# A change to a kernel

A Trainium2 kernel in Tile. Each change is traced through the code before it is run; then its result is given, and at the end why.

## The inputs

The reference program's inputs, by name, type and shape:

~~~text
L0_attn_a_x: float32 [16, 512, 256]
L0_attn_a_Wq: float32 [256, 256]
L0_attn_a_bq: float32 [256]
L0_attn_a_Wk: float32 [256, 256]
L0_attn_a_bk: float32 [256]
L0_attn_a_Wv: float32 [256, 256]
L0_attn_a_bv: float32 [256]
L0_attn_a_Wo: float32 [256, 256]
L0_attn_a_bo: float32 [256]
L0_attn_b_Wqkv: float32 [256, 768]
L0_attn_b_Wout: float32 [256, 256]
L0_attn_b_bout: float32 [256]
L0_ffn_w_gate: int32 [768, 256]
L0_ffn_w_up: int32 [768, 256]
L0_ffn_w_down: int32 [256, 768]
~~~

## The kernel

This version passes the check below.

~~~python
from contextlib import ExitStack
import concourse.bass as bass
import concourse.tile as tile
from concourse import mybir
from concourse.masks import make_identity
from concourse._compat import with_exitstack
F32 = mybir.dt.float32
I32 = mybir.dt.int32
AF = mybir.ActivationFunctionType
ALU = mybir.AluOpType
AX = mybir.AxisListType
PSUM = bass.MemoryType.PSUM
P = 128
S = 512
D = 256
H = 16
DH = 16
FF = 768
NT = S // P
NC = D // P
NF = FF // P
HALF = 32
NG = 4
WIN = P + 2 * HALF
W = NG + WIN
KC = W // 2
STARTS = [min(max(P * t - HALF, 0), S - WIN) for t in range(NT)]
SCALE = 0.25
DEQUANT = 1.0 / 127.0
EPS = 1e-5
MASKED = -1.0e30
C_PAR = 0
C_HEAD = C_PAR + 2
C_PERM = C_HEAD + 8
C_COS = C_PERM + P
C_SIN = C_COS + S
C_MASK = C_SIN + S
C_ALL = C_MASK + NT * W
G_MASK = 0
G_DIAG = G_MASK + NT * W
G_SEL = G_DIAG + D
G_ALL = G_SEL + NG
U = 64
NU = S // U
KP = HALF + S + HALF
B_SLOTS = 150.0
SWAP = [i ^ 1 for i in range(32)]
@with_exitstack
def kernel_body(
    ctx: ExitStack,
    tc: tile.TileContext,
    x: bass.AP,
    wq: bass.AP,
    wk: bass.AP,
    wv: bass.AP,
    wo: bass.AP,
    bqk: bass.AP,
    bv: bass.AP,
    bo: bass.AP,
    wqkv: bass.AP,
    wout: bass.AP,
    bout: bass.AP,
    w_gate: bass.AP,
    w_up: bass.AP,
    w_down: bass.AP,
    c_all: bass.AP,
    c_glob: bass.AP,
    c_spread: bass.AP,
    out: bass.AP,
):
    nc = tc.nc
    B = x.shape[0]
    const = ctx.enter_context(tc.tile_pool(name="const", bufs=1))
    xpool = ctx.enter_context(tc.tile_pool(name="xpool", bufs=3))
    w1 = ctx.enter_context(tc.tile_pool(name="w1", bufs=1))
    w2 = ctx.enter_context(tc.tile_pool(name="w2", bufs=2))
    w3 = ctx.enter_context(tc.tile_pool(name="w3", bufs=3))
    ps_s = ctx.enter_context(tc.tile_pool(name="ps_s", bufs=1, space=PSUM))
    ps_y = ctx.enter_context(tc.tile_pool(name="ps_y", bufs=1, space=PSUM))
    ps_u = ctx.enter_context(tc.tile_pool(name="ps_u", bufs=3, space=PSUM))
    def load_x(b):
        t = xpool.tile([P, NT, D], F32, tag="x", name=f"x_{b}")
        nc.sync.dma_start(t, x[b].rearrange("(t p) d -> p t d", p=P))
        return t
    x_next = load_x(0)
    ident = const.tile([P, P], F32, tag="ident", name="ident")
    make_identity(nc, ident)
    masks = const.tile([P, C_PERM], F32, tag="masks", name="masks")
    nc.scalar.dma_start(masks, c_all[:, 0:C_PERM])
    perm = w1.tile([P, P], F32, tag="db", name="perm")
    nc.scalar.dma_start(perm, c_all[:, C_PERM : C_PERM + P])
    cos = const.tile([P, S], F32, tag="cos", name="cos")
    nc.scalar.dma_start(cos, c_all[:, C_COS : C_COS + S])
    sins = const.tile([P, S], F32, tag="sins", name="sins")
    nc.scalar.dma_start(sins, c_all[:, C_SIN : C_SIN + S])
    cglob = const.tile([H * NG, G_ALL - G_DIAG], F32, tag="cglob", name="cglob")
    nc.scalar.dma_start(cglob, c_glob[:, G_DIAG:G_ALL])
    par_mask = masks[:, C_PAR : C_PAR + 2]
    head_mask = masks[:, C_HEAD : C_HEAD + 8]
    g_diag = cglob[:, 0:D]
    g_sel = cglob[:, D : D + NG]
    def load_w(ap, name, n=NC):
        t = const.tile([P, n, ap.shape[1]], F32, tag=name, name=name)
        nc.sync.dma_start(t, ap.rearrange("(c p) e -> p c e", p=P))
        return t
    wq_sb = load_w(wq, "wq_sb")
    wk_sb = load_w(wk, "wk_sb")
    wv_sb = load_w(wv, "wv_sb")
    wo_sb = load_w(wo, "wo_sb")
    bqk_sb = const.tile([P, 2, NC], F32, tag="bqk_sb", name="bqk_sb")
    nc.scalar.dma_start(bqk_sb, bqk)
    bv_sb = const.tile([P, NC], F32, tag="bv_sb", name="bv_sb")
    nc.scalar.dma_start(bv_sb, bv.rearrange("(c p) -> p c", p=P))
    bias_sb = {}
    for name, ap in (("bo", bo), ("bout", bout)):
        t = const.tile([P, D], F32, tag=name, name=name)
        nc.scalar.dma_start(t, ap.partition_broadcast(P))
        bias_sb[name] = t
    sign = const.tile([P, 1], F32, tag="sign", name="sign")
    nc.vector.tensor_reduce(sign, perm, AX.X, ALU.add, negate=True)
    nc.vector.tensor_scalar(sins, sins, sign, None, ALU.mult)
    mask3 = const.tile([P, 3, P], F32, tag="mask3", name="mask3")
    nc.gpsimd.memset(mask3, 0.0)
    for i in range(2):
        rows = mask3[U * i : U * i + U]
        for low in (True, False):
            nc.gpsimd.affine_select(
                out=rows,
                in_=rows,
                pattern=[[0, 3], [1 if low else -1, P]],
                compare_op=ALU.is_ge,
                fill=MASKED,
                base=0 if low else 2 * HALF,
                channel_multiplier=-1 if low else 1,
            )
    nc.gpsimd.memset(mask3[0:U, 0, 0 : HALF + NG], MASKED)
    nc.gpsimd.memset(mask3[U:P, 2, P - HALF : P], MASKED)
    def dequant(ap, name, n, by):
        raw = w1.tile([P, n, ap.shape[1]], I32, tag="ht", name=f"raw_{name}")
        nc.sync.dma_start(raw, ap.rearrange("(c p) e -> p c e", p=P))
        t = const.tile([P, n, ap.shape[1]], F32, tag=name, name=name)
        nc.vector.tensor_scalar(t, raw, by, None, ALU.mult)
        return t
    wg_sb = dequant(w_gate, "wg_sb", NC, DEQUANT)
    wu_sb = dequant(w_up, "wu_sb", NC, DEQUANT)
    wd_sb = dequant(w_down, "wd_sb", NF, 0.5 * DEQUANT)
    wqkv_sb = load_w(wqkv, "wqkv_sb")
    wout_sb = load_w(wout, "wout_sb")
    neg_half = const.tile([P, NT], F32, tag="neg_half", name="neg_half")
    nc.gpsimd.memset(neg_half, -0.5)
    va = const.tile([P, NT, H // 2, 3, DH], F32, tag="va", name="va")
    vb = const.tile([P, NT, H // 2, 3, DH], F32, tag="vb", name="vb")
    vw = [const.tile([P, NT, H // 2, 3, DH], F32, tag=f"vw{i}", name=f"vw{i}") for i in range(2)]
    kp = const.tile([P, NC, KP], F32, tag="kp", name="kp")
    for t in (va, vb, *vw, kp):
        nc.gpsimd.memset(t, 0.0)
    ps = ps_u.tile([P, S], F32, tag="u", name="ps_bo")
    for kc in range(NC):
        nc.tensor.matmul(
            ps[:, :D],
            bv_sb[:, kc : kc + 1].to_broadcast([P, P]),
            wo_sb[:, kc, :],
            start=(kc == 0),
            stop=(kc == NC - 1),
        )
    nc.vector.tensor_tensor(bias_sb["bo"], bias_sb["bo"], ps[:, :D], ALU.add)
    def layernorm_t(xt, tag):
        stats = w2.tile([P, NT, 6], F32, tag="stats", name=f"stats_{tag}")
        mv = w2.tile([P, NT, 2], F32, tag="mv", name=f"mv_{tag}")
        for t in range(NT):
            nc.vector.bn_stats(stats[:, t, :], xt[:, t, :])
            nc.vector.bn_aggr(mv[:, t, :], stats[:, t, :])
        rstd = w2.tile([P, NT], F32, tag="rstd", name=f"rstd_{tag}")
        nc.gpsimd.tensor_scalar(rstd, mv[:, :, 1], EPS, None, ALU.add)
        nc.gpsimd.tensor_tensor(rstd, rstd, neg_half, ALU.pow)
        xn = w1.tile([P, NT, D], F32, tag="xn", name=f"xn_{tag}")
        for t in range(NT):
            nc.vector.tensor_scalar(
                xn[:, t, :],
                xt[:, t, :],
                mv[:, t, 0:1],
                rstd[:, t : t + 1],
                ALU.subtract,
                ALU.mult,
            )
        xnt = w2.tile([P, NC, S], F32, tag="xnt", name=f"xnt_{tag}")
        for c in range(NC):
            ps = ps_u.tile([P, S], F32, tag="u", name=f"lt_{tag}_{c}")
            for t in range(NT):
                nc.tensor.transpose(
                    ps[:, t * P : (t + 1) * P], xn[:, t, c * P : (c + 1) * P], ident
                )
            if c == 0:
                nc.vector.tensor_copy(xnt[:, c, :], ps)
            else:
                nc.scalar.copy(xnt[:, c, :], ps)
        return xnt
    def add_bias(xt, name):
        nc.gpsimd.tensor_tensor(
            xt, xt, bias_sb[name].unsqueeze(1).to_broadcast([P, NT, D]), ALU.add
        )
    def project_out(xt, t, y_of, w_sb, n, tag):
        po = ps_u.tile([P, S], F32, tag="u", name=f"po_{tag}_{t}")
        for c in range(n):
            nc.tensor.matmul(
                po[:, :D], y_of(c), w_sb[:, c, :], start=(c == 0), stop=(c == n - 1)
            )
        nc.vector.tensor_tensor(xt[:, t, :], xt[:, t, :], po[:, :D], ALU.add)
    def values(dst, xnt, w_sb, lo, tag):
        for t in range(NT):
            ps = ps_u.tile([P, S], F32, tag="u", name=f"psv_{tag}_{t}")
            for kc in range(NC):
                nc.tensor.matmul(
                    ps[:, :D],
                    xnt[:, kc, t * P : (t + 1) * P],
                    w_sb[:, kc, lo : lo + D],
                    start=(kc == 0),
                    stop=(kc == NC - 1),
                )
            src = ps[:, :D].rearrange("p (g two d) -> p g two d", two=2, d=DH)
            if t % 2:
                nc.vector.tensor_copy(dst[:, t, :, 0::2, :], src)
            else:
                nc.scalar.copy(dst[:, t, :, 0::2, :], src)
            yield 0.9
    def channels(xnt, w_sb, lo, tag):
        ps = ps_u.tile([P, S], F32, tag="u", name=f"psc_{tag}")
        for kc in range(NC):
            nc.tensor.matmul(
                ps, w_sb[:, kc, lo : lo + P], xnt[:, kc, :], start=(kc == 0), stop=(kc == NC - 1)
            )
        return ps
    def by_channel(rden, n, pool, tag):
        rdc = pool.tile([P, n, H, DH], F32, tag="xn" if n > 1 else "rdc", name=f"rdc_{tag}")
        nc.gpsimd.tensor_copy(rdc, rden.unsqueeze(3).to_broadcast([P, n, H, DH]))
        return rdc.rearrange("p n h d -> p n (h d)")
    def split_heads(dst, src, oc):
        for par in range(2):
            nc.vector.tensor_scalar(
                dst[:, par, oc, :], src, par_mask[:, par : par + 1], None, ALU.mult
            )
    def window_attention(b, xt):
        xnt = layernorm_t(xt, f"a{b}")
        add_bias(xt, "bo")
        yield 1.0
        q = [w3.tile([P, S], F32, tag="tmp", name=f"q_{b}_{oc}") for oc in range(NC)]
        qp = w1.tile([P, 2, NC, S], F32, tag="qa", name=f"qa_{b}")
        for oc in range(NC):
            ps = channels(xnt, wk_sb, oc * P, f"ka{b}_{oc}")
            nc.scalar.activation(
                kp[:, oc, HALF : HALF + S], ps, AF.Identity, bias=bqk_sb[:, 1, oc : oc + 1]
            )
            ps = channels(xnt, wq_sb, oc * P, f"qa{b}_{oc}")
            nc.scalar.activation(q[oc], ps, AF.Identity, bias=bqk_sb[:, 0, oc : oc + 1])
            split_heads(qp, q[oc], oc)
            yield 3.6
        yield from values(va, xnt, wv_sb, 0, f"a{b}")
        nc.sync.dma_start(vw[0][HALF:P], va[0 : P - HALF])
        nc.sync.dma_start(vw[0][0:HALF, 1:NT], va[P - HALF : P, 0 : NT - 1])
        nc.sync.dma_start(vw[1][0 : P - HALF], va[HALF:P])
        nc.sync.dma_start(vw[1][P - HALF : P, 0 : NT - 1], va[0:HALF, 1:NT])
        kg = w1.tile([P, NC, 8, NG], F32, tag="kg", name=f"kg_{b}")
        for oc in range(NC):
            nc.gpsimd.tensor_tensor(
                kg[:, oc],
                kp[:, oc, HALF : HALF + NG].unsqueeze(1).to_broadcast([P, 8, NG]),
                head_mask.unsqueeze(2).to_broadcast([P, 8, NG]),
                ALU.mult,
            )
        sgp = ps_u.tile([P, NT, H * NG], F32, tag="u", name=f"sgp_{b}")
        for t in range(NT):
            for oc in range(NC):
                nc.tensor.matmul(
                    sgp[:, t, oc * 32 : oc * 32 + 32],
                    q[oc][:, t * P : (t + 1) * P],
                    kg[:, oc],
                    start=True,
                    stop=True,
                )
        sg = w1.tile([P, NT, H, NG], F32, tag="sg", name=f"sg_{b}")
        nc.vector.tensor_copy(sg, sgp.rearrange("p t (h n) -> p t h n", n=NG))
        xg = w1.tile([P, NC, H, NG], F32, tag="xg", name=f"xg_{b}")
        nc.gpsimd.tensor_copy(xg, xnt[:, :, 0:NG].unsqueeze(2).to_broadcast([P, NC, H, NG]))
        vg_ps = ps_u.tile([P, S], F32, tag="u", name=f"vgp_{b}")
        for kc in range(NC):
            nc.tensor.matmul(
                vg_ps[: H * NG, :D],
                xg[:, kc],
                wv_sb[:, kc, :],
                start=(kc == 0),
                stop=(kc == NC - 1),
            )
        vg = w1.tile([H * NG, D], F32, tag="vg", name=f"vg_{b}")
        nc.vector.tensor_tensor(vg, vg_ps[: H * NG, :D], g_diag, ALU.mult)
        yield 1.5
        y_glob = global_queries(b, q)
        yield 3.0
        def scores(t):
            mask = mask3[:, 0 if t == 0 else 2 if t == NT - 1 else 1, :]
            sc = w2.tile([P, NC, 4, 2, P + NG], F32, tag="sc", name=f"sc_{b}_{t}")
            flat = sc.rearrange("p c j two w -> p (c j two) w")
            small = w2.tile([P, 2, H], F32, tag="small", name=f"sm_{b}_{t}")
            rden = w2.tile([P, 1, H], F32, tag="rden_a", name=f"rda_{b}_{t}")
            kept[t] = sc, flat, rden
            nc.vector.tensor_copy(flat[:, :, P:], sg[:, t])
            for jj in (0, 2):
                ps = [
                    ps_u.tile([P, NC, 2, P], F32, tag="u", name=f"sa_{b}_{t}_{jj + i}")
                    for i in range(2)
                ]
                for oc in range(NC):
                    for par in range(2):
                        for half in range(2):
                            for i in range(2):
                                rows = slice(32 * (jj + i), 32 * (jj + i) + 32)
                                u = 2 * t + half
                                nc.tensor.matmul(
                                    ps[i][U * half : U * half + U, oc, par, :],
                                    qp[rows, par, oc, u * U : (u + 1) * U],
                                    kp[rows, oc, u * U : u * U + P],
                                    start=True,
                                    stop=True,
                                )
                for i in range(2):
                    nc.vector.tensor_tensor(
                        sc[:, :, jj + i, :, 0:P],
                        ps[i],
                        mask.unsqueeze(1).unsqueeze(1).to_broadcast([P, NC, 2, P]),
                        ALU.add,
                    )
                for oc in range(NC):
                    part = sc[:, oc, jj : jj + 2].rearrange("p j two w -> p (j two) w")
                    hs = slice(8 * oc + 2 * jj, 8 * oc + 2 * jj + 4)
                    nc.vector.tensor_reduce(small[:, 0, hs], part, AX.X, ALU.max, negate=True)
                    nc.gpsimd.tensor_tensor(
                        part,
                        part,
                        small[:, 0, hs].unsqueeze(2).to_broadcast([P, 4, P + NG]),
                        ALU.add,
                    )
                    nc.scalar.activation(part, part, AF.Exp, scale=SCALE)
                    nc.vector.tensor_reduce(small[:, 1, hs], part, AX.X, ALU.add)
                yield 2.4
            nc.vector.reciprocal(rden[:, 0, :], small[:, 1, :])
        def weighted(t):
            sc, flat, rden = kept.pop(t)
            pg_ps = ps_u.tile([P, S], F32, tag="u", name=f"pgp_{b}_{t}")
            pq = w2.tile([P, H, NG], F32, tag="pq", name=f"pq_{b}_{t}")
            nc.gpsimd.tensor_copy(pq, flat[:, :, P:])
            nc.tensor.transpose(pg_ps[: H * NG, :P], pq.rearrange("p h n -> p (h n)"), ident)
            rdc = by_channel(rden, 1, w1, f"a{b}_{t}")
            for oc in range(NC):
                nc.tensor.transpose(
                    pg_ps[:, (1 + oc) * P : (2 + oc) * P],
                    rdc[:, 0, oc * P : (oc + 1) * P],
                    ident,
                )
            pg = w2.tile([P, 1 + NC, P], F32, tag="pg", name=f"pgs_{b}_{t}")
            nc.vector.tensor_copy(pg[: H * NG, 0, :], pg_ps[: H * NG, :P])
            nc.scalar.copy(pg[:, 1:, :], pg_ps[:, P : 3 * P])
            db = pg[:, 1:, :]
            parts = [(oc, par) for oc in range(NC) for par in range(2)]
            pts = []
            def turn(oc, par):
                ps = ps_u.tile([P, 4, P], F32, tag="u", name=f"tp_{b}_{t}_{oc}_{par}")
                for j in range(4):
                    nc.tensor.transpose(ps[:, j, :], sc[:, oc, j, par, 0:P], ident)
                pt = w3.tile([P, 4, P], F32, tag="pt", name=f"pt_{b}_{t}_{oc}_{par}")
                if par:
                    nc.vector.tensor_copy(pt, ps)
                else:
                    nc.scalar.copy(pt, ps)
                pts.append(pt)
            turn(*parts[0])
            yield 0.8
            y_ps = ps_u.tile([P, NC, P], F32, tag="u", name=f"ya_{b}_{t}")
            for n, (oc, par) in enumerate(parts):
                if n + 1 < len(parts):
                    turn(*parts[n + 1])
                if n == 0:
                    for c in range(NC):
                        nc.tensor.matmul(
                            y_ps[:, c, :],
                            vg[:, c * P : (c + 1) * P],
                            pg[: H * NG, 0, :],
                            start=(c == 0),
                            stop=False,
                            skip_group_check=True,
                        )
                for half in range(2):
                    for j in range(4):
                        nc.tensor.matmul(
                            y_ps[32 * j : 32 * j + 32, oc, U * half : U * half + U],
                            vw[half][:, t, 4 * oc + j, par : par + 2, :],
                            pts[n][:, j, U * half : U * half + U],
                            start=False,
                            stop=True,
                            skip_group_check=True,
                        )
                yield 1.1
            yt = w2.tile([P, NC, P], F32, tag="yta", name=f"yt_{b}_{t}")
            nc.vector.tensor_tensor(yt, y_ps, db, ALU.mult)
            if t == 0:
                nc.scalar.copy(yt[:, :, 0:NG], y_glob)
            kept[t] = yt
        def finish(t):
            yt = kept.pop(t)
            project_out(xt, t, lambda c: yt[:, c, :], wo_sb, NC, f"a{b}")
            yield 0.9
        kept = {}
        yield from scores(0)
        for t in range(NT):
            if t + 1 < NT:
                yield from scores(t + 1)
            yield from weighted(t)
            if t:
                yield from finish(t - 1)
        yield from finish(NT - 1)
    def global_queries(b, q):
        R = H * NG
        qg = w1.tile([P, NC, 8, NG], F32, tag="qg", name=f"qg_{b}")
        ps = ps_u.tile([P, S], F32, tag="u", name=f"gq_{b}")
        for oc in range(NC):
            nc.gpsimd.tensor_tensor(
                qg[:, oc],
                q[oc][:, 0:NG].unsqueeze(1).to_broadcast([P, 8, NG]),
                head_mask.unsqueeze(2).to_broadcast([P, 8, NG]),
                ALU.mult,
            )
            nc.tensor.matmul(
                ps[32 * oc : 32 * oc + 32, :],
                qg[:, oc],
                kp[:, oc, HALF : HALF + S],
                start=True,
                stop=True,
            )
        gp = w3.tile([R, S], F32, tag="tmp", name=f"gp_{b}")
        small = w1.tile([R, 4], F32, tag="gsmall", name=f"gsm_{b}")
        nc.vector.tensor_reduce(small[:, 0:1], ps[:R, :], AX.X, ALU.max)
        nc.vector.tensor_scalar(small[:, 1:2], small[:, 0:1], -SCALE, None, ALU.mult)
        nc.scalar.activation(
            gp, ps[:R, :], AF.Exp, bias=small[:, 1:2], scale=SCALE, accum_out=small[:, 2:3]
        )
        nc.vector.reciprocal(small[:, 3:4], small[:, 2:3])
        tp = ps_u.tile([P, NT, R], F32, tag="u", name=f"tg_{b}")
        for c in range(NT):
            nc.tensor.transpose(tp[:, c, :], gp[:, c * P : (c + 1) * P], ident[:R, :R])
        pg = w1.tile([P, NT, R], F32, tag="pgq", name=f"pgq_{b}")
        nc.scalar.copy(pg, tp)
        og = ps_u.tile([P, S], F32, tag="u", name=f"og_{b}")
        for c in range(NT):
            nc.tensor.matmul(
                og[:R, :D],
                pg[:, c, :],
                va[:, c, :, 0::2, :],
                start=(c == 0),
                stop=(c == NT - 1),
            )
        om = w1.tile([R, D], F32, tag="om", name=f"om_{b}")
        nc.vector.scalar_tensor_tensor(
            om, og[:R, :D], small[:, 3:4], g_diag, ALU.mult, ALU.mult
        )
        yp = ps_u.tile([P, NC, NG], F32, tag="u", name=f"yg_{b}")
        for oc in range(NC):
            nc.tensor.matmul(
                yp[:, oc, :], om[:, oc * P : (oc + 1) * P], g_sel, start=True, stop=True
            )
        yg = w1.tile([P, NC, NG], F32, tag="yg", name=f"ygs_{b}")
        nc.vector.tensor_copy(yg, yp)
        return yg
    def feed_forward(b, xt, tag):
        xnt = layernorm_t(xt, f"{tag}{b}")
        yield 1.0
        ht = w1.tile([P, NF, S], F32, tag="ht", name=f"ht_{tag}{b}")
        for f in range(NF):
            gate = channels(xnt, wg_sb, f * P, f"g{tag}{b}_{f}")
            up = channels(xnt, wu_sb, f * P, f"u{tag}{b}_{f}")
            th = w3.tile([P, S], F32, tag="tmp", name=f"th_{tag}{b}_{f}")
            nc.scalar.activation(th, gate, AF.Tanh, scale=0.5)
            nc.vector.scalar_tensor_tensor(th, th, 1.0, gate, ALU.add, ALU.mult)
            nc.vector.tensor_tensor(ht[:, f, :], th, up, ALU.mult)
            yield 3.5
        for t in range(NT):
            project_out(
                xt, t, lambda c: ht[:, c, t * P : (t + 1) * P], wd_sb, NF, f"{tag}{b}"
            )
            yield 2.6
    def rotary_attention(b, xt):
        xnt = layernorm_t(xt, f"b{b}")
        add_bias(xt, "bout")
        yield 2.0
        yield from values(vb, xnt, wqkv_sb, 2 * D, f"b{b}")
        def rotated(dst, src, tag):
            t1 = w3.tile([P, S], F32, tag="tmpb", name=f"t1_{tag}")
            nc.vector.stream_shuffle(t1, src, SWAP)
            nc.gpsimd.tensor_tensor(dst, src, cos, ALU.mult)
            nc.vector.tensor_tensor(t1, t1, sins, ALU.mult)
            nc.vector.tensor_tensor(dst, dst, t1, ALU.add)
        qp = w1.tile([P, 2, NC, S], F32, tag="qb", name=f"qb_{b}")
        qr = w1.tile([P, 2, NC, S], F32, tag="qr", name=f"qr_{b}")
        kt = w1.tile([P, NC, S], F32, tag="kt", name=f"kt_{b}")
        kr = w1.tile([P, NC, S], F32, tag="kr", name=f"kr_{b}")
        for oc in range(NC):
            qt = w3.tile([P, S], F32, tag="tmpb", name=f"qt_{b}_{oc}")
            qrt = w3.tile([P, S], F32, tag="tmpb", name=f"qrt_{b}_{oc}")
            ps = channels(xnt, wqkv_sb, oc * P, f"qb{b}_{oc}")
            nc.scalar.copy(qt, ps)
            ps = channels(xnt, wqkv_sb, D + oc * P, f"kb{b}_{oc}")
            nc.scalar.copy(kt[:, oc, :], ps)
            split_heads(qp, qt, oc)
            rotated(qrt, qt, f"q{b}_{oc}")
            split_heads(qr, qrt, oc)
            rotated(kr[:, oc, :], kt[:, oc, :], f"k{b}_{oc}")
            yield 6.0
        den = w1.tile([P, NT, H], F32, tag="den", name=f"den_{b}")
        for oc in range(NC):
            for par in range(2):
                for t in range(NT):
                    ps = ps_s.tile([P, 4, S], F32, tag="s", name=f"dn_{b}_{oc}_{par}_{t}")
                    for j in range(4):
                        rows = slice(32 * j, 32 * j + 32)
                        nc.tensor.matmul(
                            ps[:, j, :],
                            qp[rows, par, oc, t * P : (t + 1) * P],
                            kt[rows, oc, :],
                            start=True,
                            stop=True,
                        )
                    for j in range(4):
                        h = 8 * oc + 2 * j + par
                        nc.scalar.activation(
                            ps[:, j, :],
                            ps[:, j, :],
                            AF.Exp,
                            scale=SCALE,
                            accum_out=den[:, t, h : h + 1],
                        )
                    yield 4.6
        rden = w1.tile([P, NT, H], F32, tag="rden", name=f"rden_{b}")
        nc.vector.reciprocal(rden, den)
        db = w1.tile([P, NC, S], F32, tag="db", name=f"db_{b}")
        rdc = by_channel(rden, NT, w1, f"b{b}")
        for oc in range(NC):
            bp = ps_u.tile([P, S], F32, tag="u", name=f"dbp_{b}_{oc}")
            for t in range(NT):
                nc.tensor.transpose(
                    bp[:, t * P : (t + 1) * P], rdc[:, t, oc * P : (oc + 1) * P], ident
                )
            nc.scalar.copy(db[:, oc, :], bp)
        yield 1.0
        yt = db
        for oc in range(NC):
            y_ps = ps_y.tile([P, S], F32, tag="y", name=f"yb_{b}_{oc}")
            for c in range(NT):
                n = S - c * P
                for par in range(2):
                    tag = f"{b}_{oc}_{c}_{par}"
                    ps = ps_s.tile([P, 4, S], F32, tag="s", name=f"nm_{tag}")
                    for j in range(4):
                        rows = slice(32 * j, 32 * j + 32)
                        nc.tensor.matmul(
                            ps[:, j, :n],
                            kr[rows, oc, c * P : (c + 1) * P],
                            qr[rows, par, oc, c * P :],
                            start=True,
                            stop=True,
                        )
                    pt = w2.tile([P, 4, S], F32, tag="ptb", name=f"ptb_{tag}")
                    nc.scalar.activation(pt[:, :, :n], ps[:, :, :n], AF.Exp, scale=SCALE)
                    nc.gpsimd.affine_select(
                        out=pt[:, :, :P],
                        in_=pt[:, :, :P],
                        pattern=[[0, 4], [1, P]],
                        compare_op=ALU.is_ge,
                        fill=0.0,
                        base=0,
                        channel_multiplier=-1,
                    )
                    for j in range(4):
                        rows = slice(32 * j, 32 * j + 32)
                        nc.tensor.matmul(
                            y_ps[rows, c * P :],
                            vb[:, c, 4 * oc + j, par : par + 2, :],
                            pt[:, j, :n],
                            start=(c == 0 and par == 0),
                            stop=(c == NT - 1 and par == 1),
                        )
                    yield 1.0 + 3.4 * n / S
            nc.vector.tensor_tensor(yt[:, oc, :], y_ps, db[:, oc, :], ALU.mult)
        for t in range(NT):
            project_out(
                xt, t, lambda c: yt[:, c, t * P : (t + 1) * P], wout_sb, NC, f"b{b}"
            )
            yield 1.5
    def chain(*parts):
        for p in parts:
            yield from p
    def store(b):
        nc.sync.dma_start(out[b].rearrange("(t p) d -> p t d", p=P), xs[b])
        yield 0.0
    def alone(work):
        return sum(work)
    def side_by_side(first, second, lengths):
        done = [0.0, 0.0]
        streams = [first, second]
        while streams[0] or streams[1]:
            k = 0 if streams[0] and (not streams[1] or done[0] <= done[1]) else 1
            step = next(streams[k], None)
            if step is None:
                streams[k] = None
            else:
                done[k] += step / lengths[k]
    xs = {0: x_next, 1: load_x(1)}
    a_len = alone(window_attention(0, xs[0]))
    f_len = alone(feed_forward(0, xs[0], "f"))
    for b in range(B):
        second, at = [], 0.0
        if b + 1 < B:
            second.append(window_attention(b + 1, xs[b + 1]))
            at += a_len
        if b:
            second += [feed_forward(b - 1, xs[b - 1], "h"), store(b - 1)]
            at += f_len
        if b + 1 < B:
            second.append(feed_forward(b + 1, xs[b + 1], "f"))
            at += f_len
        side_by_side(rotary_attention(b, xs[b]), chain(*second), (B_SLOTS, at))
        if b + 2 < B:
            xs[b + 2] = load_x(b + 2)
    alone(chain(feed_forward(B - 1, xs[B - 1], "h"), store(B - 1)))
def _constants():
    import numpy as np
    p = np.arange(P)
    c_all = np.zeros((P, C_ALL), np.float32)
    for par in range(2):
        c_all[:, C_PAR + par] = (p // DH) % 2 == par
    for h in range(P // DH):
        c_all[:, C_HEAD + h] = p // DH == h
    even = p[p % 2 == 0]
    c_all[even + 1, C_PERM + even] = -1.0
    c_all[even, C_PERM + even + 1] = 1.0
    i = ((p % DH) // 2).astype(np.float32)
    theta = np.power(np.float32(10000.0), np.float32(-2.0) * (i - np.float32(1.0)) / np.float32(DH))
    ang = np.arange(S, dtype=np.float32)[None, :] * theta.astype(np.float32)[:, None]
    c_all[:, C_COS : C_COS + S] = np.cos(ang)
    c_all[:, C_SIN : C_SIN + S] = np.sin(ang)
    c_glob = np.zeros((H * NG, G_ALL), np.float32)
    seen = 0
    for t in range(NT):
        key = STARTS[t] + np.arange(WIN)
        query = P * t + p
        window = np.abs(query[:, None] - key[None, :]) <= HALF
        first = np.broadcast_to(t > 0, (P, NG))
        ok = np.concatenate([first, window | (key < NG)[None, :]], axis=1)
        at = C_MASK + t * W
        c_all[:, at : at + W] = np.where(ok, 0.0, MASKED)
        new = np.concatenate([np.zeros(NG, bool), key >= seen])
        c_glob[:, G_MASK + t * W : G_MASK + (t + 1) * W] = np.where(new, 0.0, MASKED)
        seen = STARTS[t] + WIN
    r = np.arange(H * NG)
    c_glob[:, G_DIAG : G_DIAG + D] = (np.arange(D) // DH)[None, :] == (r // NG)[:, None]
    c_glob[:, G_SEL : G_SEL + NG] = np.arange(NG)[None, :] == (r % NG)[:, None]
    c_spread = (np.arange(D) // DH)[None, :] == np.arange(H)[:, None]
    return c_all, c_glob, c_spread.astype(np.float32)
def kernel(**inputs):
    import numpy as np
    import concourse.bacc as bacc
    from concourse.bass_utils import run_bass_kernel_spmd
    a = {k.removeprefix("L0_"): np.asarray(v) for k, v in inputs.items()}
    c_all, c_glob, c_spread = _constants()
    cols = lambda v: v.reshape(NC, P).T
    sent = {
        "x": a["attn_a_x"],
        "wq": a["attn_a_Wq"].T,
        "wk": a["attn_a_Wk"].T,
        "wv": a["attn_a_Wv"].T,
        "wo": a["attn_a_Wo"].T,
        "bqk": np.stack([cols(a["attn_a_bq"]), cols(a["attn_a_bk"])], axis=1),
        "bv": a["attn_a_bv"],
        "bo": a["attn_a_bo"],
        "wqkv": a["attn_b_Wqkv"],
        "wout": a["attn_b_Wout"],
        "bout": a["attn_b_bout"],
        "w_gate": a["ffn_w_gate"].T,
        "w_up": a["ffn_w_up"].T,
        "w_down": a["ffn_w_down"].T,
        "c_all": c_all,
        "c_glob": c_glob,
        "c_spread": c_spread,
    }
    nc = bacc.Bacc("TRN2", target_bir_lowering=False, num_devices=1)
    arrays, args = {}, []
    for name, v in sent.items():
        v = np.ascontiguousarray(v)
        arrays[f"in_{name}_dram"] = v
        args.append(
            nc.dram_tensor(
                f"in_{name}_dram", v.shape, mybir.dt.from_np(v.dtype), kind="ExternalInput"
            ).ap()
        )
    args.append(
        nc.dram_tensor("out_0_dram", sent["x"].shape, F32, kind="ExternalOutput").ap()
    )
    with tile.TileContext(nc) as tc:
        kernel_body(tc, *args)
    r = run_bass_kernel_spmd(nc, [arrays], core_ids=[0])
    return r.results[0]["out_0_dram"]
~~~

## The check

Each version is built for the chip and then run in the instruction-level simulator with its race detector on. The run must end, and the outputs must be finite and agree with the reference within bounds. A version can fail by a data race, a semaphore race, a deadlock, NaN or inf, wrong values, a read of memory that it has not written, or a refusal by the build. The simulator fills memory that was never written with NaN and refuses most reads of bytes that still belong to an earlier tile. Tile gives a tile its slot at its first write; tiles of one tag take their slots in the order in which the code first writes them, while other ready work may be reordered; a deadlock over slots is found when the kernel is built.

## Change 1, to the kernel above

~~~diff
--- before.py
+++ after.py
@@ -43,7 +43,9 @@
 U = 64
 NU = S // U
 KP = HALF + S + HALF
-B_SLOTS = 150.0
+B_SLOTS = 160.0
+A_WORK = 55.0
+F_WORK = 31.0
 SWAP = [i ^ 1 for i in range(32)]
 @with_exitstack
 def kernel_body(
@@ -164,7 +166,7 @@
             stop=(kc == NC - 1),
         )
     nc.vector.tensor_tensor(bias_sb["bo"], bias_sb["bo"], ps[:, :D], ALU.add)
-    def layernorm_t(xt, tag):
+    def normalize(xt, tag):
         stats = w2.tile([P, NT, 6], F32, tag="stats", name=f"stats_{tag}")
         mv = w2.tile([P, NT, 2], F32, tag="mv", name=f"mv_{tag}")
         for t in range(NT):
@@ -183,6 +185,8 @@
                 ALU.subtract,
                 ALU.mult,
             )
+        return xn
+    def turned(xn, tag):
         xnt = w2.tile([P, NC, S], F32, tag="xnt", name=f"xnt_{tag}")
         for c in range(NC):
             ps = ps_u.tile([P, S], F32, tag="u", name=f"lt_{tag}_{c}")
@@ -239,10 +243,8 @@
             nc.vector.tensor_scalar(
                 dst[:, par, oc, :], src, par_mask[:, par : par + 1], None, ALU.mult
             )
-    def window_attention(b, xt):
-        xnt = layernorm_t(xt, f"a{b}")
+    def window_attention(b, xt, xnt):
         add_bias(xt, "bo")
-        yield 1.0
         q = [w3.tile([P, S], F32, tag="tmp", name=f"q_{b}_{oc}") for oc in range(NC)]
         qp = w1.tile([P, 2, NC, S], F32, tag="qa", name=f"qa_{b}")
         for oc in range(NC):
@@ -292,8 +294,8 @@
             )
         vg = w1.tile([H * NG, D], F32, tag="vg", name=f"vg_{b}")
         nc.vector.tensor_tensor(vg, vg_ps[: H * NG, :D], g_diag, ALU.mult)
-        yield 1.5
-        y_glob = global_queries(b, q)
+        glob = global_queries(b, q)
+        next(glob)
         yield 3.0
         def scores(t):
             mask = mask3[:, 0 if t == 0 else 2 if t == NT - 1 else 1, :]
@@ -342,7 +344,7 @@
                     nc.vector.tensor_reduce(small[:, 1, hs], part, AX.X, ALU.add)
                 yield 2.4
             nc.vector.reciprocal(rden[:, 0, :], small[:, 1, :])
-        def weighted(t):
+        def weighted(t, at_last=None):
             sc, flat, rden = kept.pop(t)
             pg_ps = ps_u.tile([P, S], F32, tag="u", name=f"pgp_{b}_{t}")
             pq = w2.tile([P, H, NG], F32, tag="pq", name=f"pq_{b}_{t}")
@@ -397,11 +399,13 @@
                             stop=True,
                             skip_group_check=True,
                         )
+                if n == 2 and at_last:
+                    at_last()
                 yield 1.1
             yt = w2.tile([P, NC, P], F32, tag="yta", name=f"yt_{b}_{t}")
             nc.vector.tensor_tensor(yt, y_ps, db, ALU.mult)
             if t == 0:
-                nc.scalar.copy(yt[:, :, 0:NG], y_glob)
+                nc.scalar.copy(yt[:, :, 0:NG], kept["glob"])
             kept[t] = yt
         def finish(t):
             yt = kept.pop(t)
@@ -409,9 +413,14 @@
             yield 0.9
         kept = {}
         yield from scores(0)
+        next(glob)
         for t in range(NT):
             if t + 1 < NT:
                 yield from scores(t + 1)
+            if t == 0:
+                next(glob)
+                yield from weighted(0, lambda: kept.update(glob=next(glob)))
+                continue
             yield from weighted(t)
             if t:
                 yield from finish(t - 1)
@@ -442,11 +451,13 @@
             gp, ps[:R, :], AF.Exp, bias=small[:, 1:2], scale=SCALE, accum_out=small[:, 2:3]
         )
         nc.vector.reciprocal(small[:, 3:4], small[:, 2:3])
+        yield
         tp = ps_u.tile([P, NT, R], F32, tag="u", name=f"tg_{b}")
         for c in range(NT):
             nc.tensor.transpose(tp[:, c, :], gp[:, c * P : (c + 1) * P], ident[:R, :R])
         pg = w1.tile([P, NT, R], F32, tag="pgq", name=f"pgq_{b}")
         nc.scalar.copy(pg, tp)
+        yield
         og = ps_u.tile([P, S], F32, tag="u", name=f"og_{b}")
         for c in range(NT):
             nc.tensor.matmul(
@@ -460,6 +471,7 @@
         nc.vector.scalar_tensor_tensor(
             om, og[:R, :D], small[:, 3:4], g_diag, ALU.mult, ALU.mult
         )
+        yield
         yp = ps_u.tile([P, NC, NG], F32, tag="u", name=f"yg_{b}")
         for oc in range(NC):
             nc.tensor.matmul(
@@ -467,26 +479,27 @@
             )
         yg = w1.tile([P, NC, NG], F32, tag="yg", name=f"ygs_{b}")
         nc.vector.tensor_copy(yg, yp)
-        return yg
-    def feed_forward(b, xt, tag):
-        xnt = layernorm_t(xt, f"{tag}{b}")
-        yield 1.0
+        yield yg
+    def feed_forward(b, xt, xnt, tag, between=lambda f: None):
         ht = w1.tile([P, NF, S], F32, tag="ht", name=f"ht_{tag}{b}")
         for f in range(NF):
             gate = channels(xnt, wg_sb, f * P, f"g{tag}{b}_{f}")
-            up = channels(xnt, wu_sb, f * P, f"u{tag}{b}_{f}")
             th = w3.tile([P, S], F32, tag="tmp", name=f"th_{tag}{b}_{f}")
             nc.scalar.activation(th, gate, AF.Tanh, scale=0.5)
             nc.vector.scalar_tensor_tensor(th, th, 1.0, gate, ALU.add, ALU.mult)
+            yield 1.7
+            up = channels(xnt, wu_sb, f * P, f"u{tag}{b}_{f}")
             nc.vector.tensor_tensor(ht[:, f, :], th, up, ALU.mult)
-            yield 3.5
+            between(f)
+            yield 1.7
         for t in range(NT):
             project_out(
                 xt, t, lambda c: ht[:, c, t * P : (t + 1) * P], wd_sb, NF, f"{tag}{b}"
             )
             yield 2.6
-    def rotary_attention(b, xt):
-        xnt = layernorm_t(xt, f"b{b}")
+    def rotary_attention(b, xt, xn):
+        yield 12.0
+        xnt = turned(xn, f"b{b}")
         add_bias(xt, "bout")
         yield 2.0
         yield from values(vb, xnt, wqkv_sb, 2 * D, f"b{b}")
@@ -540,53 +553,66 @@
         nc.vector.reciprocal(rden, den)
         db = w1.tile([P, NC, S], F32, tag="db", name=f"db_{b}")
         rdc = by_channel(rden, NT, w1, f"b{b}")
-        for oc in range(NC):
+        def turn_den(oc):
             bp = ps_u.tile([P, S], F32, tag="u", name=f"dbp_{b}_{oc}")
             for t in range(NT):
                 nc.tensor.transpose(
                     bp[:, t * P : (t + 1) * P], rdc[:, t, oc * P : (oc + 1) * P], ident
                 )
             nc.scalar.copy(db[:, oc, :], bp)
-        yield 1.0
         yt = db
-        for oc in range(NC):
-            y_ps = ps_y.tile([P, S], F32, tag="y", name=f"yb_{b}_{oc}")
-            for c in range(NT):
-                n = S - c * P
-                for par in range(2):
-                    tag = f"{b}_{oc}_{c}_{par}"
-                    ps = ps_s.tile([P, 4, S], F32, tag="s", name=f"nm_{tag}")
-                    for j in range(4):
-                        rows = slice(32 * j, 32 * j + 32)
-                        nc.tensor.matmul(
-                            ps[:, j, :n],
-                            kr[rows, oc, c * P : (c + 1) * P],
-                            qr[rows, par, oc, c * P :],
-                            start=True,
-                            stop=True,
-                        )
-                    pt = w2.tile([P, 4, S], F32, tag="ptb", name=f"ptb_{tag}")
-                    nc.scalar.activation(pt[:, :, :n], ps[:, :, :n], AF.Exp, scale=SCALE)
-                    nc.gpsimd.affine_select(
-                        out=pt[:, :, :P],
-                        in_=pt[:, :, :P],
-                        pattern=[[0, 4], [1, P]],
-                        compare_op=ALU.is_ge,
-                        fill=0.0,
-                        base=0,
-                        channel_multiplier=-1,
-                    )
-                    for j in range(4):
-                        rows = slice(32 * j, 32 * j + 32)
-                        nc.tensor.matmul(
-                            y_ps[rows, c * P :],
-                            vb[:, c, 4 * oc + j, par : par + 2, :],
-                            pt[:, j, :n],
-                            start=(c == 0 and par == 0),
-                            stop=(c == NT - 1 and par == 1),
-                        )
-                    yield 1.0 + 3.4 * n / S
-            nc.vector.tensor_tensor(yt[:, oc, :], y_ps, db[:, oc, :], ALU.mult)
+        strips = [slice(32 * j, 32 * j + 32) for j in range(4)]
+        y_of = {}
+        def numerators(oc, c, par):
+            n = S - c * P
+            tag = f"{b}_{oc}_{c}_{par}"
+            ps = ps_s.tile([P, 4, S], F32, tag="s", name=f"nm_{tag}")
+            for j, rows in enumerate(strips):
+                nc.tensor.matmul(
+                    ps[:, j, :n],
+                    kr[rows, oc, c * P : (c + 1) * P],
+                    qr[rows, par, oc, c * P :],
+                    start=True,
+                    stop=True,
+                )
+            pt = w2.tile([P, 4, S], F32, tag="ptb", name=f"ptb_{tag}")
+            nc.scalar.activation(pt[:, :, :n], ps[:, :, :n], AF.Exp, scale=SCALE)
+            nc.gpsimd.affine_select(
+                out=pt[:, :, :P],
+                in_=pt[:, :, :P],
+                pattern=[[0, 4], [1, P]],
+                compare_op=ALU.is_ge,
+                fill=0.0,
+                base=0,
+                channel_multiplier=-1,
+            )
+            return pt
+        def products(oc, c, par, pt):
+            n = S - c * P
+            first, last = c == 0 and par == 0, c == NT - 1 and par == 1
+            if first:
+                y_of[oc] = ps_y.tile([P, S], F32, tag="y", name=f"yb_{b}_{oc}")
+            for j, rows in enumerate(strips):
+                nc.tensor.matmul(
+                    y_of[oc][rows, c * P :],
+                    vb[:, c, 4 * oc + j, par : par + 2, :],
+                    pt[:, j, :n],
+                    start=first,
+                    stop=last,
+                )
+            if last:
+                nc.vector.tensor_tensor(yt[:, oc, :], y_of[oc], db[:, oc, :], ALU.mult)
+        groups = [(oc, c, par) for oc in range(NC) for c in range(NT) for par in range(2)]
+        pts = []
+        for i, g in enumerate(groups):
+            pts.append(numerators(*g))
+            if i:
+                products(*groups[i - 1], pts[i - 1])
+            if i in (3, 5):
+                turn_den((i - 3) // 2)
+            yield 1.0 + 3.4 * (S - g[1] * P) / S
+        products(*groups[-1], pts[-1])
+        yield 4.0
         for t in range(NT):
             project_out(
                 xt, t, lambda c: yt[:, c, t * P : (t + 1) * P], wout_sb, NC, f"b{b}"
@@ -599,7 +625,8 @@
         nc.sync.dma_start(out[b].rearrange("(t p) d -> p t d", p=P), xs[b])
         yield 0.0
     def alone(work):
-        return sum(work)
+        for _ in work:
+            pass
     def side_by_side(first, second, lengths):
         done = [0.0, 0.0]
         streams = [first, second]
@@ -611,23 +638,56 @@
             else:
                 done[k] += step / lengths[k]
     xs = {0: x_next, 1: load_x(1)}
-    a_len = alone(window_attention(0, xs[0]))
-    f_len = alone(feed_forward(0, xs[0], "f"))
-    for b in range(B):
-        second, at = [], 0.0
+    xn = {}
+    xnt = {}
+    def norm(stage, b):
+        xn[stage] = normalize(xs[b], f"{stage}{b}")
+    def turn(stage, b):
+        xnt[stage] = turned(xn[stage], f"{stage}{b}")
+    def beside(b):
         if b + 1 < B:
-            second.append(window_attention(b + 1, xs[b + 1]))
-            at += a_len
+            for i, step in enumerate(window_attention(b + 1, xs[b + 1], xnt["a"])):
+                if i == 8 and b:
+                    norm("h", b - 1)
+                if i == 14 and b:
+                    turn("h", b - 1)
+                yield step
+            norm("f", b + 1)
+        elif b:
+            norm("h", b - 1)
+            turn("h", b - 1)
+        def turn_f(f):
+            if f == 4 and b + 1 < B:
+                turn("f", b + 1)
+        def load_a(f):
+            if b + 2 < B and f == 1:
+                norm("a", b + 2)
+            if b + 2 < B and f == 4:
+                turn("a", b + 2)
         if b:
-            second += [feed_forward(b - 1, xs[b - 1], "h"), store(b - 1)]
-            at += f_len
-        if b + 1 < B:
-            second.append(feed_forward(b + 1, xs[b + 1], "f"))
-            at += f_len
-        side_by_side(rotary_attention(b, xs[b]), chain(*second), (B_SLOTS, at))
+            yield from feed_forward(b - 1, xs[b - 1], xnt["h"], "h", turn_f)
+            yield from store(b - 1)
+        elif b + 1 < B:
+            turn("f", b + 1)
         if b + 2 < B:
             xs[b + 2] = load_x(b + 2)
-    alone(chain(feed_forward(B - 1, xs[B - 1], "h"), store(B - 1)))
+        if b + 1 < B:
+            yield from feed_forward(b + 1, xs[b + 1], xnt["f"], "f", load_a)
+    with tc.manual_schedule(engines={mybir.EngineType.PE}):
+        norm("a", 0)
+        turn("a", 0)
+        alone(window_attention(0, xs[0], xnt["a"]))
+        norm("f", 0)
+        turn("f", 0)
+        norm("a", 1)
+        alone(feed_forward(0, xs[0], xnt["f"], "f", lambda f: f == 4 and turn("a", 1)))
+        for b in range(B):
+            norm("b", b)
+            work = (A_WORK + F_WORK if b + 1 < B else 0.0) + (F_WORK if b else 0.0)
+            side_by_side(rotary_attention(b, xs[b], xn["b"]), beside(b), (B_SLOTS, work))
+        norm("h", B - 1)
+        turn("h", B - 1)
+        alone(chain(feed_forward(B - 1, xs[B - 1], xnt["h"], "h"), store(B - 1)))
 def _constants():
     import numpy as np
     p = np.arange(P)
~~~

### Trace

1. The diff, hunk by hunk:
   - Constants: `B_SLOTS` becomes 160.0. `A_WORK` 55.0 and `F_WORK` 31.0 are new.
   - `layernorm_t` splits into `normalize` (stats, and `xn` in w1 tag "xn", bufs=1) and `turned` (`xnt` in w2 tag "xnt", bufs=2, plus ps_u transposes).
   - `window_attention` takes `xnt`. Its 1.0 and 1.5 yields go.
   - `global_queries` becomes a generator advanced four times.
   - `weighted` gains `at_last`. `y_glob` becomes `kept["glob"]`.
   - `feed_forward` takes `xnt`, places `up` after a yield, and calls `between(f)`.
   - `rotary_attention` takes `xn` and yields 12.0 before `turned`. `turn_den(oc)` runs at i = 3 and 5. `products` trails `numerators` by one group.
   - Driver: `norm`, `turn` and `beside(b)` are new, all under `tc.manual_schedule(engines={mybir.EngineType.PE})`.

2. `global_queries` split. Yields fall after the reciprocal, after `pg`, after `om`, and at `yield yg`. The calls are `next(glob)` before `yield 3.0`, one after `scores(0)`, one before `weighted(0)`, and one in `at_last` at n == 2. The fourth returns `yg`, and `kept["glob"]` is set before `if t == 0: nc.scalar.copy(...)`. `kept = {}` is made before any of these updates. The integer keys used by `pop` do not meet "glob". Closed.

3. `continue` for t = 0. The old loop skipped `finish` at t = 0 too, so `finish(0)` still comes at t = 1. Closed.

4. "tmp" ring, 3 slots: q0, q1, gp. Is q released before `th` needs it? `scores` reads `qp`, not q, and q is last read by `sgp` and `qg`. `gp` is last read by the `tp` transposes after `scores(0)`. The next `th` comes after the whole window attention. Closed.

5. ps_u, 3 banks. In `feed_forward`, `gate` is read by Tanh and by `scalar_tensor_tensor`, both traced before `up`. In `weighted`, `y_ps` is first written after `turn(1)`. At n == 2 `yp` takes a bank beside `y_ps`. The n = 3 `pt` copy was traced earlier, so that bank drains. PSUM totals 4 + 1 + 3 = 8 banks, unchanged. Closed.

6. `products` lag. "ptb" has 2 slots: `numerators(i)` writes pt_i while pt_(i-1) is live, and pt_(i-2) was read by `products(i-2)`, traced earlier. ps_s has one buffer, freed by the Exp of group i-1, which needs only a ptb slot. For ps_y, the second `y_of` starts with the products of group 8, after the oc = 0 multiply is traced. `turn_den(0)` at i = 3 and `turn_den(1)` at i = 5 both precede the db reads, at i = 8 and at the end. Closed.

7. "xnt", 2 slots. For a middle b the order is a(b+1), b(b), h(b-1), f(b+1), a(b+2). h is written at i == 14, when a(b+1) is past its last read in `xg`. f is written at f == 4 of "h", while h is live and b's projections are over. a(b+2) is written while f is live and h is done. At most two are live. Closed.

8. Tag "xn" in w1 has one slot. Its users are every `normalize` result and also `rdc`, because `by_channel` uses `tag="xn" if n > 1 else "rdc"` and the rotary call passes n = NT = 4. The last reads of each are PE transposes: those in `turned` for `xn`, those in `turn_den` for `rdc`. Each new write waits for the previous holder's transposes, and PE now keeps the written order. Is any PE reader of a later holder written before a PE reader of the earlier one?

9. The meeting at b = 0, by the numbers. `work` = 55 + 31 = 86. Rotary yields: 12.0 + 2.0 + 4 × 0.9 + 2 × 6.0 = 29.6, then 16 × 4.6 = 73.6, giving 103.2. So done[0] = 103.2/160 = 0.645 when the last `den` step has been taken. The next rotary step traces `rdc` and `numerators` for i = 0 and adds 4.4, so done[0] = 107.6/160 = 0.6725.

10. The other stream at b = 0:
    - Projections 7.2, values 3.6, then 3.0, giving 13.8.
    - scores(0) 4.8, scores(1) 4.8 and weighted(0) 0.8 + 4.4 = 5.2, giving 28.6.
    - t = 1 and t = 2 add 10.9 each, giving 50.4.
    - weighted(3) brings 55.6, finish(2) 56.5, finish(3) 57.4.

    At 55.6, done[1] = 0.6465. Since 0.645 <= 0.6465, the rotary stream steps and `rdc_b0` is written, with done[0] = 0.6725. Then done[1] goes to 0.657 and 0.6674, both below 0.6725, so the second stream keeps stepping. It leaves `window_attention` and runs `norm("f", b + 1)`, then `elif b + 1 < B: turn("f", b + 1)` in the same step.

11. The order in the shared slot is thus `rdc_b0`, then `xn_f1`. The PE order is `turned` for f1, and only later `turn_den(0)` at i = 3 and `turn_den(1)` at i = 5. The f1 transposes read `xn_f1`, whose write waits for the slot. The slot is released only after `turn_den(1)`, which stands behind those transposes on PE. That is a cycle. The count has slack: rotary would have to reach i = 5 (121.85/160 = 0.76) before 0.667 for the cycle to vanish.

12. Middle b, `work` = 117. turn("f") is traced when the second stream stands at 57.4 + 13.6 + 1.7 = 72.7, and `rdc` follows near 0.645 × 117 = 75.5. `turn_den(1)` is near 89.1, and norm("a") comes at 88.2 + 5.1 = 93.3. No overlap. norm("h") at i == 8 comes after the rotary `turned`, since 12/160 = 0.075 is passed at 9.0 of the second stream. Closed.

13. Last b = B-1. `norm("b", b)` fills the slot. Rotary steps first and stops at `yield 12.0` before `turned`. Then `beside` enters `elif b:` and runs `norm("h", b - 1)` and `turn("h", b - 1)`. The h transposes on PE wait for `xn_h`, which waits for the b transposes, written later on PE. This is a second cycle, independent of the weights. B is at least 2, since `load_x(1)` is unconditional.

14. What `manual_schedule` does is not printed. Its name and engine argument say that PE instructions keep code order. The Trainium skill (TensorE page) has matmuls start and complete in program order, with only weight loads pulled ahead, so the hardware would not undo the cycle either. The forecast is a deadlock over the single "xn" slot, met first at b = 0 between `rdc_b0` and `xn_f1`, and again in the last trip between `xn_b` and `xn_h`. Both are fixed by the trace order. The remaining doubt is whether the scheduler may still move PE work.

Verdict before the run: it deadlocks (chance of passing: 5 in 100).

### Result

The version deadlocked.

~~~text
DeadlockException: Deadlock detected!
Tile x_3_3436 (needed by I-3437, InstDMACopy from kernel.py::85) is waiting for a slot of tag 'x' of pool 'xpool' (bufs=3); all of that tag's slots are held by x_0_79, x_1_163, x_2_1964.
Tile xn_f1_1946 (needed by I-1947, InstTensorScalarPtr from kernel.py::180) is waiting for a slot of tag 'xn' of pool 'w1' (bufs=1); all of that tag's slots are held by rdc_b0_1913.
If the tiles on a line above must be live at the same time, raise bufs= for their tag or give some of them another tag.
  line 764, in kernel: with tile.TileContext(nc) as tc:
~~~

## Trying a fix

Steps 9 to 11 found this fault: `xn_f1_1946` waits for the one "xn" slot, held by `rdc_b0_1913`, whose releasing transposes stand later on PE. The `x_3_3436` line follows from the stall. Step 13's second cycle, `xn_b` against `xn_h`, is mended too.

~~~diff
--- before.py
+++ after.py
@@ -236,5 +236,5 @@
         return ps
     def by_channel(rden, n, pool, tag):
-        rdc = pool.tile([P, n, H, DH], F32, tag="xn" if n > 1 else "rdc", name=f"rdc_{tag}")
+        rdc = pool.tile([P, n, H, DH], F32, tag="kt" if n > 1 else "rdc", name=f"rdc_{tag}")
         nc.gpsimd.tensor_copy(rdc, rden.unsqueeze(3).to_broadcast([P, n, H, DH]))
         return rdc.rearrange("p n h d -> p n (h d)")
@@ -655,4 +655,5 @@
             norm("f", b + 1)
         elif b:
+            yield 3.0
             norm("h", b - 1)
             turn("h", b - 1)
~~~

`kt` is last read before `rdc` is written, and the next `kt` follows both `turn_den` calls. Both tiles take 4096 bytes, so space stays the same; a second "xn" slot would add 4096 to roughly 212000. In the last trip 3.0/31 = 0.097 exceeds 12/160 = 0.075, so `turned` for b precedes `norm("h", b - 1)`. The remaining risk is another ordering cycle on PE that the first hid. Chance of passing: 87 in 100.

The patched version passed the check.

The run confirms the forecast: both edits together pass, though the patched version was not run on a chip. The "kt" hunk cures the cycle in the message by taking the rotary `rdc` out of the "xn" ring. For the PE readers, its new waits order nothing that was not ordered already: `rdc` needs `rden`, and so every `den` matmul that reads `kt`, and the next `kt` is copied from matmuls that stand behind both `turn_den` calls on PE. No run tested `yield 3.0` alone. It gives up tracing `norm("h", b - 1)` beside the first rotary step, and its order rests on step weights.

## Why change 1 failed

The rule is that a slot is released only after its holder's last reader. Where PE keeps its written order, a later holder's PE reader must not be written ahead of a PE reader of the earlier holder. The rule comes from the code and the message. Before the change, `rdc` with its transposes, and each `xn` with its own, were traced inside one step, so no other stream could come between them.

On a chip. The build stops while the instructions are being ordered, so no program exists and nothing reaches a chip.

The trace in hindsight. The forecast was right, by the right cause. Steps 9 to 11 decided it. Step 11 is false in "121.85/160": 103.2 + 4.4 + 4.4 + 3.55 + 3.55 + 2.7 = 121.8, and 0.76 stands. Its claim that the cycle vanishes only if rotary reaches i = 5 before 0.667 is false too: it also vanishes if `rdc_b0` is traced after `turn("f", 1)`, as when 103.2/`B_SLOTS` exceeds 0.6674, so on that side the slack is only 0.6674 - 0.645 = 0.022. Step 12's positions 72.7, 75.5, 89.1 and 93.3 recount correctly. Step 13's second cycle is sound in the code, but no run showed it; the patched version removes it with `yield 3.0`. Step 14 rested on the unprinted `manual_schedule`; the result settles that PE work was not moved out of the cycle.

To carry over. When a change fixes PE order and interleaves two generators that share a bufs=1 tag, place each tile's first write and last PE reader on one merged trace, first and last trips included. A later holder with a PE reader that comes before the earlier holder's last PE reader deadlocks.
